# A change to a kernel

A Trainium2 kernel in raw Bass. Each change is traced through the code before it is run; then its result is given, and at the end why.

## The inputs

From the reference program:

~~~python
kernel_name = 'mk_prb_d2_jaxref_r8_5f08c1'
~~~

The reference program's inputs, by name, type and shape:

~~~text
L0_attn_x: float32 [1, 2048, 256]
L0_attn_Wqk: float32 [256, 256]
L0_attn_bqk: float32 [256]
L0_attn_Wv: float32 [256, 256]
L0_attn_bv: float32 [256]
L0_attn_Wu: float32 [256, 256]
L0_attn_bu: float32 [256]
L0_attn_Wo: float32 [256, 256]
L0_attn_bo: float32 [256]
L0_attn_ln_g: float32 [256]
L0_attn_ln_b: float32 [256]
L0_ffn_router_weight: float32 [8, 256]
L0_ffn_sh_gate: float32 [1024, 256]
L0_ffn_sh_up: float32 [1024, 256]
L0_ffn_sh_down: float32 [256, 1024]
L0_ffn_r_gate: float32 [128, 256]
L0_ffn_r_up: float32 [128, 256]
L0_ffn_r_down: float32 [256, 128]
L1_attn_W_q: float32 [256, 256]
L1_attn_W_dkv: float32 [64, 256]
L1_attn_W_uk: float32 [256, 64]
L1_attn_W_uv: float32 [256, 64]
L1_attn_W_o_w: float32 [256, 256]
L1_attn_W_o_b: float32 [256]
L1_ffn_gate_w: float32 [704, 256]
L1_ffn_up_w: float32 [704, 256]
L1_ffn_down_w: float32 [256, 704]
L1_ffn_gate_s: float32 [704]
L1_ffn_up_s: float32 [704]
L1_ffn_down_s: float32 [256]
~~~

## The kernel

This version passes the check below. Parts that the changes do not touch are left out, as marked.

~~~python
from contextlib import ExitStack
import concourse.bass as bass
from concourse import mybir
F32 = mybir.dt.float32
F32R = mybir.dt.float32r
BF16 = mybir.dt.bfloat16
ALU = mybir.AluOpType
ACT = mybir.ActivationFunctionType
AX_X = mybir.AxisListType.X
P = 128
T = 2048
D = 256
HEADS = 16
DH = D // HEADS
BLK = 512
NB = T // BLK
TPB = BLK // P
KD = D // P
INTER = 1024
MS = INTER // P
M0 = MS + 1
NR = 8
LAT = 64
M1 = 6
EPS = 1e-5
PAIRS = HEADS // 2
STACK = 3 * DH
QK_SCALE = 1.0 / DH ** 0.5
HI, LO = 0, 1
PASSES = ((HI, HI), (HI, LO), (LO, HI))
NEG = -1e30
RIGHT = "right"
LEAD, LAG = 12, 2
NSTK = 3
RAW1 = KD * 512 + KD * 264 + KD * D + 2 * KD * M0 * P + M0 * D
RAW2 = KD * D + KD * 2 * LAT + 2 * D + 2 * KD * M1 * P + M1 * D + KD * D
def tally(plan, signals):
    count, table = {}, {}
    for step in plan:
        for name, n in signals[step[0]]:
            count[name] = count.get(name, 0) + n
            table[name, step] = count[name]
    return table
def stage1_plan():
    plan = [("ln", 0), ("w", 0), ("w", 1), ("T", 0, 0), ("T", 0, 1), ("wp", 2), ("proj", 0), ("w", 3), ("proj", 1),
            ("proj", 2), ("w", 4), ("proj", 3), ("w", 5), ("xb", 0)]
    for b in range(NB):
        for i in range(TPB):
            if b:
                plan.append(("proj", TPB * b + i))
            plan += [("ffn", b, 2 * i), ("ffn", b, 2 * i + 1)]
            if i == 1 and b + 1 < NB:
                plan += [("ln", b + 1), ("xb", b + 1)]
        if b + 1 < NB:
            plan += [("T", b + 1, 0), ("ffn", b, MS), ("comb", b), ("kv", b), ("T", b + 1, 1)]
            plan += [("down", TPB * b + i) for i in range(TPB)]
    b = NB - 1
    plan.remove(("ffn", b, 2 * TPB - 1))
    plan += [("kv", b), ("ffn", b, 2 * TPB - 1), ("kvx",), ("qT", 0, 0), ("ffn", b, MS), ("comb", b), ("qT", 0, 1)]
    plan += [("out", 0, 0), ("out", 0, 1)] + [("down", TPB * b + i) for i in range(3)]
    plan += [("oT", 0, 0), ("down", T // P - 1), ("oT", 0, 1), ("wo", 0, 0), ("wo", 0, 1), ("ln2", 0), ("into2",)]
    return plan
SIGNALS1 = {
    "into2": [("ones_set", 2), ("vv_set", 2)], "into3": [("slot_zero", 2)], "spare": [("slot_zero", 4)],
    "w": [("w_hi", 1), ("w_lo", 1)],
    "wp": [("w_hi", 1), ("wp_lo", 1)],
    "ln": [("stats", TPB), ("aggr", TPB), ("vareps", 1), ("rstd", 1), ("ln_done", TPB)],
    "xb": [("xb_done", 1)],
    "T": [("T_done", 1), ("T_hi", 1), ("T_lo", 1)],
    "proj": [("proj_done", 1), ("z_done", 2), ("top_done", 1), ("zrelu", 1), ("act_z", 2), ("q_done", 1), ("zt", 1), ("quv", 2)],
    "ffn": [("gu_done", 1), ("tanh_done", 1), ("w_done", 1), ("h_raw", 1), ("h_hi", 1), ("h_lo", 1)],
    "kv": [("kv_done", 1)],
    "comb": [("gap", 1), ("egap", 1), ("comb_step", 3)],
    "down": [("down_done", 1), ("routed", 1), ("res_done", 1)],
}
def stage2_plan(head):
    def chain(b):
        return {"qT": [("qT", b, 0)], "qT'": [("qT", b, 1)], "out": [("out", b, 0)], "out'": [("out", b, 1)],
                "oT": [("oT", b, 0)], "oT'": [("oT", b, 1)], "wo": [("wo", b, 0)],
                "wo'": [("wo", b, 1), ("ln2", b), ("xb2", b)], "xT": [("xT", b, 0)], "xT'": [("xT", b, 1)]}
    plan = [("xb2", 0), ("xT", 0, 0), ("w2", 0), ("xT", 0, 1), ("w2", 1), ("w2", 2), ("w2", 3), ("w2s",), ("w2p", 5), ("w2", 4)]
    for b in range(NB):
        nxt = chain(b + 1) if b + 1 < NB else dict.fromkeys(chain(0), [])
        plan += [("q", b, 0)] + nxt["qT"]
        if b == 0:
            plan += [("w2d",), ("w2", 6), ("w2p", 7)]
        plan += [("f1", b, 0), ("q", b, 1), ("st", b, 0)] + nxt["qT'"]
        plan += [("f1", b, 1), ("c", b)] + nxt["out"] + nxt["out'"]
        if b == NB - 1:
            plan += [("spare",)]
        plan += [("f1", b, 2), ("k", b, 0), ("f1", b, 3), ("k", b, 1), ("st", b, 1)] + nxt["oT"]
        plan += [("f1", b, 4)] + nxt["oT'"] + nxt["wo"] + [("f1", b, 5)] + nxt["wo'"]
        plan += [("v", b, 0), ("v", b, 1)]
        if b == NB - 1:
            plan += head
        plan += [("d1", b, 0), ("d1", b, 1)] + nxt["xT"] + nxt["xT'"]
    plan += [("into3",)]
    return plan
SIGNALS2 = {
    "w2": [("w2_hi", 1), ("w2_lo", 1)],
    "w2p": [("w2_hi", 1), ("w2p_lo", 1)],
    "w2s": [("scaled", 2)],
    "w2d": [("down_scaled", 1)],
    "kvx": [("kv_raw", 1), ("kv_hi", 1), ("kv_lo", 1), ("ln_halved", 2)],
    "qT": [("T2_done", 1), ("T2_hi", 1), ("T2_lo", 1)],
    "oT": [("T2_done", 1), ("T2_hi", 1), ("T2_lo", 1)],
    "xT": [("T2_done", 1), ("T2_hi", 1), ("T2_lo", 1)],
    "out": [("nat_done", 1), ("o_stats", 2), ("o_aggr", 2), ("o_eps", 1), ("o_rstd", 1), ("o_centred", 1),
            ("o_norm", 2), ("o_gate", 1), ("nat_free", 1)],
    "wo": [("nat_done", 1), ("nat_free", 1)],
    "ln2": [("stats2", TPB), ("aggr2", TPB), ("vareps2", 1), ("rstd2", 1), ("ln2_done", TPB)],
    "xb2": [("xb2_done", 1)],
    "q": [("col_done", 1), ("col_hi", 1), ("col_lo", 1)],
    "k": [("col_done", 1), ("col_hi", 1), ("col_lo", 1)],
    "c": [("col_done", 1), ("col_hi", 1), ("col_lo", 1)],
    "v": [("nat_done", 1), ("nat_free", 1)],
    "f1": [("gu2_done", 1), ("tanh2_done", 1), ("w2_done", 1), ("h2_raw", 1), ("h2_hi", 1), ("h2_lo", 1)],
    "st": [("staged", 16 * 6)],
    "d1": [("nat_done", 1), ("nat_free", 1)],
}
def stage3_plan():
    steps = [(j, p) for j in range(NB) for p in range(PAIRS)]
    maxima, ends, begins, turn = [], [], [], []
    for s in steps:
        begins.append(len(maxima) + 1)
        maxima.append(("ld", *s))
        for n, unit in enumerate((i, c, e) for i in range(TPB) for c in range(s[0] + 1) for e in range(2)):
            maxima.append(("mx", *s, *unit))
            if n == 3:
                maxima += turn
        turn = [("mt", *s)]
        maxima.append(("mr", *s))
        ends.append(len(maxima) + 6)
    maxima += turn
    plan, done, products, extras = [], 0, [], []
    for n, s in enumerate(steps):
        count = TPB * (s[0] + 1)
        for kt in range(count):
            after = ends[n + 1] - ends[n] if n + 1 < len(steps) else 0
            goal = min(len(maxima), ends[n] + LEAD + kt * after // count)
            if n + NSTK < len(steps):
                goal = min(goal, begins[n + NSTK])
            goal = max(done, goal)
            half = max((done + goal) // 2, min(goal, ends[n]))
            plan += maxima[done:half]
            plan.append(("sxd" if kt >= TPB * s[0] else "sx", *s, kt))
            plan += maxima[half:goal]
            done = goal
            products.append(("pv", *s, kt))
            if len(products) > LAG:
                step = products.pop(0)
                plan.append(step)
                if step[3] == TPB * (step[1] + 1) - 1:
                    plan.append(("cx", *step[1:3]))
                    extras.append(("ct", *step[1:3]))
                    if step[2] == PAIRS - 1:
                        extras += [(kind, step[1], i) for i in range(TPB) for kind in ("fa", "fb")]
                elif extras:
                    plan.append(extras.pop(0))
    plan += products + extras
    plan += [("cx", *steps[-1]), ("ct", *steps[-1])] + [(k, NB - 1, i) for i in range(TPB) for k in ("fa", "fb")]
    return plan
SIGNALS3 = {
    "ld": [],
    "mx": [("mx_done", 1), ("mx_red", 1)],
    "mr": [("m_all", 1)],
    "mt": [("m_turned", 1), ("m_neg", 1)],
    "sx": [("s_done", 1), ("p_exp", 1)],
    "sxd": [("s_done", 1), ("p_exp", 1), ("p_masked", 1)],
    "pv": [("pv_done", 1)],
    "cx": [("cx_out", 1)],
    "ct": [("cx_turned", 1), ("cx_rden", 1), ("cx_norm", 2)],
    "fa": [("fin_turned", 1), ("fin_hi", 1), ("fin_lo", 1)],
    "fb": [("fin_done", 1), ("fin_sum", 1)],
}
def build(nc, A, out):
    plan3 = stage3_plan()
    cut = min(plan3.index(("sxd", 0, 0, 0)), plan3.index(("ld", 0, 2)))
    plan = stage1_plan() + stage2_plan(plan3[:cut]) + plan3[cut:]
    at = tally(plan, {**SIGNALS1, **SIGNALS2, **SIGNALS3})
    def before(step, kinds, n=1):
        where = plan.index(step) if step else len(plan)
        for s in reversed(plan[:where]):
            if s[0] in kinds:
                n -= 1
                if n == 0:
                    return s
        return None
    ctx = ExitStack()
    with ctx:
        def sb(name, shape, dt=F32, scope=ctx, side=None):
            return scope.enter_context(nc.sbuf_tensor(name, shape, dt, side=side))
        x = sb("x_res", [P, T // P, D])
        ident = sb("ident", [P, P])
        mvar = sb("mvar", [P, 3, TPB, 2])
        stat = sb("stat", [P, 3, TPB, 6])
        rstd = sb("rstd_c", [P, 3, TPB])
        veps = sb("veps_c", [P, 3, TPB])
        mhalf = sb("mhalf", [P, TPB])
        s12 = ExitStack()
        qn = sb("qn", [P, T // P, D], F32, s12, RIGHT)
        un = sb("un", [P, T // P, D], F32, s12, RIGHT)
        lng = sb("lng", [P, D], F32, s12, RIGHT)
        bdmask = sb("bdmask", [P, P], F32, s12, RIGHT)
        lnb = sb("lnb", [P, D], F32, s12, RIGHT)
        wo0 = sb("wo0", [P, 2, KD, D], F32R, s12, RIGHT)
        kvr = sb("kvr", [P, 2, P], F32, s12, RIGHT)
        kvb = sb("kvb", [P, 2, 2, P], F32R, s12, RIGHT)
        wqv = sb("wqv", [P, 2, KD, 512], F32R, s12, RIGHT)
        xn1 = sb("xn1", [P, TPB, D], F32, s12, RIGHT)
        qT2 = wqv
        on = xn1
        s1, raw_scope = ExitStack(), ExitStack()
        wur = sb("wur", [P, 2, KD, 264], F32R, s1)
        wg = sb("wg", [P, 2, KD, M0 * P], F32R, s1)
        wup = sb("wup", [P, 2, KD, M0 * P], F32R, s1)
        wdn = sb("wdn", [P, 2, M0, D], F32R, s1)
        bias_z = sb("bias_z", [P, 776], F32, s1)
        bo0 = sb("bo0", [P, D], F32, s1)
        xT1 = sb("xT1", [P, 2, KD, BLK], F32R, s1)
        z = sb("z", [P, 2, 776], F32, s1)
        zr = sb("zr", [P, 2, D], F32, s1)
        ez = sb("ez", [P, 2, D], F32, s1)
        tz = sb("tz", [P, 2, 2 * D], F32, s1)
        vn = sb("vn", [P, 2, TPB, D], F32, s1)
        tg1 = sb("tg1", [P, 2, BLK], F32, s1)
        hr1 = sb("hr1", [P, 2, BLK], F32, s1)
        raw1 = sb("raw1", [P, RAW1], F32, raw_scope)
        raw_scope.close()
        hT1 = sb("hT1", [P, 2, M0, BLK], F32R, s1)
        top = sb("top", [P, T // P, 8], F32, s1)
        gate = sb("gate", [P, 4, T // P], F32, s1)
        s1.close()
        s23 = ExitStack()
        vv = sb("vv", [P, T // P, HEADS, 32], F32, s23)
        wo1 = sb("wo1", [P, 2, KD, D], F32R, s23)
        s2, raw2_scope = ExitStack(), ExitStack()
        wq1 = sb("wq1", [P, 2, KD, D], F32R, s2)
        wc1 = sb("wc1", [P, 2, KD, 2 * LAT], F32R, s2)
        wk1 = sb("wk1", [LAT, 2, D], F32R, s2)
        wv1 = sb("wv1", [LAT, 2, D], F32R, s2)
        wg1 = sb("wg1", [P, 2, KD, M1 * P], F32R, s2)
        wu1 = sb("wu1", [P, 2, KD, M1 * P], F32R, s2)
        wd1 = sb("wd1", [P, 2, M1, D], F32R, s2)
        ones_row = sb("ones_row", [HEADS, 2, P], F32, s2)
        gs1 = sb("gs1", [P, M1], F32, s2)
        us1 = sb("us1", [P, M1], F32, s2)
        gus1 = sb("gus1", [P, M1], F32, s2)
        ds1 = sb("ds1", [P, D], F32, s2)
        bo1 = sb("bo1", [P, D], F32, s2)
        xT2 = sb("xT2", [P, 2, KD, BLK], F32R, s2)
        cT = sb("cT", [P, 2, BLK], F32R, s2)
        tg2 = sb("tg2", [P, 2, BLK], F32, s2)
        hr2 = sb("hr2", [P, 2, BLK], F32, s2)
        raw2 = sb("raw2", [P, RAW2], F32, raw2_scope)
        raw2_scope.close()
        qks = sb("qks", [P, 2, 2, BLK], F32R, s2)
        hT2 = sb("hT2", [P, 2, M1, BLK], F32R, s2)
        s2.close()
        s12.close()
        early = ExitStack()
        ks01 = sb("ks01", [P, 2, T], F32R, early, RIGHT)
        qs = sb("qs", [P, NSTK, 2, BLK], F32R, early, RIGHT)
        cmask = sb("cmask", [P, BLK], F32, early, RIGHT)
        junk = sb("junk", [P, 2, BLK], BF16, early, RIGHT)
        mT = sb("mT", [2 * TPB, 2, P], F32R, early, RIGHT)
        mxp = sb("mxp", [P, 2, 2 * TPB, NB], F32, early, RIGHT)
        mall = sb("mall", [P, 2, 2 * TPB], F32, early, RIGHT)
        ks2 = sb("ks2", [P, T], F32R, s23)
        ks = [ks01[:, 0, :], ks01[:, 1, :], ks2[:]]
        pr = sb("pr", [P, 4, 2, BLK], F32, s23)
        cxT = sb("cxT", [P, 2, 2 * P], F32, s23)
        rden = sb("rden", [P, 2, 2, 4], F32, s23)
        cx = sb("cx", [P, 2, TPB, D], F32, s23)
        fT = sb("fT", [P, 2, KD, P], F32R, s23)
        yo = sb("yo", [P, 2, D], F32, s23)
        s23.close()
        early.close()
        bank = [ctx.enter_context(nc.psum_tensor(f"bank{i}", [P, 512], F32)) for i in range(4)]
        pairA = ctx.enter_context(nc.psum_tensor("pairA", [P, 2, 512], F32))
        pairB = ctx.enter_context(nc.psum_tensor("pairB", [P, 2, 512], F32))
        gu = [pairA, pairB]
        scr_q = nc.dram_tensor("scr_q", [HEADS, STACK + 1, T], F32, kind="Internal").ap()
        scr_k = nc.dram_tensor("scr_k", [HEADS, STACK + 1, T], F32, kind="Internal").ap()
        names = {n for sig in (SIGNALS1, SIGNALS2, SIGNALS3) for v in sig.values() for n, _ in v}
        names |= {"x_first", "x_rest", "z_bias_in", "qv_in", "gate_up_in", "down_in", "const_in", "mhalf_set",
                  "small2_in", "large2_in", "vec2_in", "ones_set", "ones_stored", "vv_set", "cmask_in", "ident_in", "slot_zero"}
        names |= {f"stack_in{i}" for i in range(NSTK)} | {f"{n}{i}" for n in ("m_row", "fin_stored") for i in range(2)}
        S = {n: ctx.enter_context(nc.semaphore(n)) for n in sorted(names)}
        def wait(eng, name, step):
            eng.wait_ge(S[name], at[name, step])
        def wait_stacks(eng, j, p):
            s = j * PAIRS + p
            eng.wait_ge(S[f"stack_in{s % NSTK}"], 64 * (s // NSTK + 1))
        def wait_row(eng, s):
            eng.wait_ge(S[f"m_row{s % 2}"], 32 * (s // 2 + 1))
        def last(kind):
            return before(None, (kind,))
        def stage1_over(eng):
            for name, kinds in (("down_done", "down"), ("kv_done", "kv"), ("res_done", "down"), ("h_hi", "ffn"),
                                ("h_lo", "ffn"), ("act_z", "proj"), ("quv", "proj"), ("q_done", "proj"), ("egap", "comb")):
                wait(eng, name, last(kinds))
        def stage2_over(eng):
            for name, kinds in (("nat_done", "d1"), ("nat_free", "d1"), ("col_lo", "k"), ("T2_hi", "xT"), ("T2_lo", "xT"),
                                ("h2_hi", "f1"), ("h2_lo", "f1"), ("o_gate", "out"), ("staged", "st")):
                wait(eng, name, last(kinds))
        def product(pe, out, lhsT, rhs, n, start=True, stop=True):
            steps = [(k, a, b) for k in range(n) for a, b in PASSES]
            for i, (k, a, b) in enumerate(steps):
                mm = pe.matmul(out, lhsT(a, k), rhs(b, k), start=start and i == 0, stop=stop and i == len(steps) - 1)
            return mm
        def tiles(i, w=P):
            return slice(i * w, (i + 1) * w)
        def landing(raw, shapes):
            at, views = 0, []
            for k, n in shapes:
                views.append(raw[:, at:at + k * n].rearrange("p (k n) -> p k n", k=k))
                at += k * n
            return views
        split1 = [wqv, wur, wg, wup, wdn, wo0]
        raw1v = landing(raw1, [(t.shape[2], t.shape[3]) for t in split1])
        scale1 = [1.0, 1.0, 1.0, 1.0, 0.5, 1.0]
        source1 = ["w_qv", "w_ur", "w_gate", "w_up", "w_down", "w_o"]
        arrived1 = [("qv_in", 32)] * 2 + [("gate_up_in", 32)] * 2 + [("down_in", 32)] * 2
        split2 = [wq1, wc1, wk1, wv1, wg1, wu1, wd1, wo1]
        raw2v = landing(raw2, [(KD, D), (KD, 2 * LAT), (1, D), (1, D), (KD, M1 * P), (KD, M1 * P), (M1, D), (KD, D)])
        arrived2 = [("small2_in", 64)] * 4 + [("large2_in", 64)] * 4
        source2 = ["w_q1", "w_c1", "w_k1", "w_v1", "w_gate1", "w_up1", "w_down1", "w_o1"]
        def halves2(i):
            if i in (2, 3):
                return raw2v[i][0:LAT, 0, :], split2[i][:, HI, :], split2[i][:, LO, :]
            return raw2v[i], split2[i][:, HI], split2[i][:, LO]
        bank_kv, bank_T, bank_n = bank[0], bank[1], bank[2:4]
        shared_free = {"T": "T_lo", "qT": "T2_lo", "oT": "T2_lo", "xT": "T2_lo",
                       "mt": "m_neg", "ct": "cx_norm", "fa": "fin_lo", "fb": "fin_sum"}
        nat_free = {"proj": "z_done", "down": "res_done", "out": "nat_free", "wo": "nat_free", "v": "nat_free",
                    "d1": "nat_free", "mx": "mx_red"}
        turn_of = {"down": "down_done", "mx": "mx_done"}
        def nat_bank(step):
            return None if step[0] == "proj" else (at[turn_of.get(step[0], "nat_done"), step] - 1) % 2
        nat_users = {}
        holder = [None, None]
        for s in plan:
            if s[0] in nat_free:
                mine = (0, 1) if nat_bank(s) is None else (nat_bank(s),)
                nat_users[s] = [h for i, h in enumerate(holder) if i in mine and h]
                for i in mine:
                    holder[i] = s
        def wait_nat(pe, step):
            for user in nat_users[step]:
                wait(pe, nat_free[user[0]], user)
        def wait_shared(pe, step):
            prev = before(step, tuple(shared_free))
            if prev:
                wait(pe, shared_free[prev[0]], prev)
        block = ctx.enter_context(nc.Block())
        @block.sync
        def _(sp):
# ... lines 359 to 385 left out
            for step in plan:
                if step[0] == "st":
# ... lines 388 to 390 left out
                    for hf in range(2):
                        for r, part in enumerate(parts):
                            sp.dma_start(scratch[hf * 8:(hf + 1) * 8, tiles(r, DH), tiles(b, BLK)],
                                         qks[:, part, hf, :].bitcast(F32)).then_inc(S["staged"], 16)
                elif step[0] == "ld":
                    _, j, p = step
                    s = j * PAIRS + p
                    if s == 0:
# ... lines 399 to 401 left out
                        sp.dma_start(cmask[:], A["causal"]).then_inc(S["cmask_in"], 16)
                    if s < NSTK:
                        sp.wait_ge(S["slot_zero"], 2 * (s + 1))
                    else:
                        jj, pp = divmod(s - NSTK, PAIRS)
                        wait(sp, "s_done", ("sxd", jj, pp, TPB * (jj + 1) - 1))
                    for e in range(2):
                        sp.dma_start(ks[s % NSTK][64 * e:64 * e + STACK + 1, 0:(j + 1) * BLK].bitcast(F32),
                                     scr_k[2 * p + e, :, 0:(j + 1) * BLK]).then_inc(S[f"stack_in{s % NSTK}"], 16)
                        sp.dma_start(qs[64 * e:64 * e + STACK + 1, s % NSTK, e, :].bitcast(F32),
                                     scr_q[2 * p + e, :, tiles(j, BLK)]).then_inc(S[f"stack_in{s % NSTK}"], 16)
                elif step[0] == "mt":
                    _, j, p = step
                    s = j * PAIRS + p
                    wait(sp, "m_neg", step)
                    for e in range(2):
                        sp.dma_start(qs[64 * e + STACK:64 * e + STACK + 1, s % NSTK, e, :].bitcast(F32),
                                     mT[TPB * e:TPB * (e + 1), s % 2, :].bitcast(F32)).then_inc(S[f"m_row{s % 2}"], 16)
                elif step[0] == "fb":
# ... lines 421 to 426 left out
        def _(pe):
            def turn(psum, src, i):
                return pe.transpose(psum, src, ident[:])
            pe.wait_ge(S["ident_in"], 16)
            scores = 0
            for step in plan:
# ... lines 433 to 466 left out
                elif kind == "kv":
                    b = step[1]
                    for i in range(TPB):
# ... lines 470 to 472 left out
                        for hf in range(2):
                            mm = pe.matmul(bank_kv[:, tiles(hf)], qn[:, n, tiles(hf)], vn[:, b % 2, i, tiles(hf)],
                                           start=(n == 0 and hf == 0), stop=(n == T // P - 1), skip_group_check=True)
                    mm.then_inc(S["kv_done"], 1)
                elif kind == "down":
# ... lines 478 to 563 left out
                elif kind == "mx":
                    _, j, p, i, c, e = step
                    slot = (j * PAIRS + p) % NSTK
                    wait_stacks(pe, j, p)
                    w = BLK if c < j else (i + 1) * P
# ... lines 569 to 577 left out
                elif kind in ("sx", "sxd"):
                    _, j, p, kt = step
                    slot = (j * PAIRS + p) % NSTK
                    off = max(0, kt - TPB * j) * P
                    wait_row(pe, j * PAIRS + p)
                    if scores >= 2:
                        pe.wait_ge(S["p_exp"], scores - 1)
                    for e in range(2):
                        mm = pe.matmul(gu[scores % 2][:, e, off:], ks[slot][:, tiles(kt)], qs[:, slot, e, off:],
                                       start=True, stop=True)
                    mm.then_inc(S["s_done"], 1)
                    scores += 1
                elif kind == "pv":
                    _, j, p, kt = step
                    own = ("sxd" if kt >= TPB * j else "sx", j, p, kt)
                    g = at["s_done", own] - 1
                    off = max(0, kt - TPB * j) * P
                    wait(pe, "p_masked" if own[0] == "sxd" else "p_exp", own)
                    if kt == 0 and (j or p):
                        wait(pe, "cx_out", before(step, ("cx",)))
                    todo = [(e, hf) for hf in range(2) for e in range(2) if off < (hf + 1) * 2 * P]
                    for e, hf in todo:
                        lo = max(off, hf * 2 * P)
                        c = 2 * e + hf
                        mm = pe.matmul(bank[0][32 * c:32 * c + 32, lo - hf * 2 * P:2 * P], vv[:, kt, 2 * p + e, :],
                                       pr[:, g % 4, e, lo:(hf + 1) * 2 * P], start=(kt == 0),
                                       stop=(kt == TPB * j + 2 * hf + 1))
                    mm.then_inc(S["pv_done"], 1)
                elif kind == "ct":
# ... lines 607 to 626 left out
        def _(act):
            for step in plan:
# ... lines 629 to 678 left out
                elif kind in ("qT", "oT", "xT"):
                    _, b, k = step
                    wait(act, "T2_done", step)
                    if kind == "qT" and b == 0:
                        wait(act, "proj_done", last("proj"))
                    to = xT2 if kind == "xT" else qT2
# ... lines 685 to 724 left out
                elif kind in ("sx", "sxd"):
                    _, j, p, kt = step
                    g = at["s_done", step] - 1
                    off = max(0, kt - TPB * j) * P
                    wait(act, "s_done", step)
                    if g >= 4:
# ... lines 731 to 749 left out
        def _(dve):
            def normalise(which, source, to, count, sems, waits):
                stats, aggr, eps, rs, done = sems
                for i in range(count):
                    dve.bn_stats(stat[:, which, i, :], source(i)).then_inc(S[stats], 1)
                dve.wait_ge(S[stats], waits[stats])
                for i in range(count):
                    dve.bn_aggr(mvar[:, which, i, :], stat[:, which, i, :]).then_inc(S[aggr], 1)
                dve.wait_ge(S[aggr], waits[aggr])
                dve.tensor_scalar(veps[:, which, 0:count], mvar[:, which, 0:count, 1], EPS, None, ALU.add)\
                    .then_inc(S[eps], 1)
                dve.wait_ge(S[rs], waits[rs])
                for i in range(count):
                    dve.tensor_scalar(to(i), source(i), mvar[:, which, i, 0:1], rstd[:, which, i:i + 1],
                                      ALU.subtract, ALU.mult).then_inc(S[done[i]], 1)
            def normalise_gain(source, to, gain, bias, count, sems, waits):
                stats, aggr, eps, rs, centred, done = sems
                for i in range(count):
                    dve.bn_stats(stat[:, 1, i, :], source(i)).then_inc(S[stats], 1)
                dve.wait_ge(S[stats], waits[stats])
                for i in range(count):
                    dve.bn_aggr(mvar[:, 1, i, :], stat[:, 1, i, :]).then_inc(S[aggr], 1)
                dve.wait_ge(S[aggr], waits[aggr])
                dve.tensor_scalar(veps[:, 1, 0:count], mvar[:, 1, 0:count, 1], EPS, None, ALU.add).then_inc(S[eps], 1)
                for i in range(count):
                    dve.scalar_tensor_tensor(to(i), source(i), mvar[:, 1, i, 0:1], gain, ALU.subtract, ALU.mult)\
                        .then_inc(S[centred[i]], 1)
                dve.wait_ge(S[rs], waits[rs])
                for name in set(centred):
                    dve.wait_ge(S[name], waits[name])
                for i in range(count):
                    dve.scalar_tensor_tensor(to(i), to(i), rstd[:, 1, i:i + 1], bias, ALU.mult, ALU.add)\
                        .then_inc(S[done], 1)
            def low(out, raw, hi, sem, scale=1.0):
                if scale == 1.0:
                    dve.tensor_tensor(out, raw, hi, ALU.subtract).then_inc(S[sem], 1)
                else:
                    dve.scalar_tensor_tensor(out, raw, scale, hi, ALU.mult, ALU.subtract).then_inc(S[sem], 1)
# ... lines 788 to 1005 left out
        def _(pool):
            pool.memset(mhalf[:], -0.5).then_inc(S["mhalf_set"], 1)
            pool.wait_ge(S["mhalf_set"], 1)
            def power(which, count, sem_in, value, sem_out):
                pool.wait_ge(S[sem_in], value)
                pool.tensor_tensor(rstd[:, which, 0:count], veps[:, which, 0:count], mhalf[:, 0:count], ALU.pow)\
                    .then_inc(S[sem_out], 1)
            for step in plan:
# ... lines 1014 to 1099 left out
                elif kind == "sxd":
                    _, j, p, kt = step
                    g = at["s_done", step] - 1
                    off = (kt - TPB * j) * P
                    square = pr[:, g % 4, :, off:off + P]
                    wait(pool, "p_exp", step)
                    pool.affine_select(out=square, in_=square, compare_op=ALU.is_ge, fill=0.0, base=0,
                                       pattern=[[0, 2], [1, P]], channel_multiplier=-1).then_inc(S["p_masked"], 1)
def kernel(**inputs):
# ... lines 1109 to 1112 left out
    def padded(w, axis):
        pad = [(0, 0)] * w.ndim
        pad[axis] = (0, M1 * P - w.shape[axis])
        return np.pad(w, pad)
# ... lines 1117 to 1149 left out
    for name, value in laid.items():
        value = np.ascontiguousarray(value)
        arrays[f"in_{name}"] = value
        aps[name] = nc.dram_tensor(f"in_{name}", value.shape, mybir.dt.from_np(value.dtype), kind="ExternalInput").ap()
    out = nc.dram_tensor("out_y", (T, D), F32, kind="ExternalOutput").ap()
# ... lines 1155 to 1158 left out
~~~

## The check

Each version is built for the chip and then run in the instruction-level simulator with its race detector on. The run must end, and the outputs must be finite and agree with the reference within bounds. A version can fail by a data race, a semaphore race, a deadlock, NaN or inf, wrong values, a read of memory that it has not written, or a refusal by the build. The simulator fills memory that was never written with NaN and refuses most reads of bytes that still belong to an earlier tile.

## Change 1, to the kernel above

~~~diff
--- before.py
+++ after.py
@@ -121,9 +121,10 @@
 def stage3_plan():
     steps = [(j, p) for j in range(NB) for p in range(PAIRS)]
     maxima, ends, begins, turn = [], [], [], []
-    for s in steps:
+    for n, s in enumerate(steps):
         begins.append(len(maxima) + 1)
-        maxima.append(("ld", *s))
+        if n < NSTK:
+            maxima.append(("ld", *s))
         for n, unit in enumerate((i, c, e) for i in range(TPB) for c in range(s[0] + 1) for e in range(2)):
             maxima.append(("mx", *s, *unit))
             if n == 3:
@@ -144,6 +145,8 @@
             half = max((done + goal) // 2, min(goal, ends[n]))
             plan += maxima[done:half]
             plan.append(("sxd" if kt >= TPB * s[0] else "sx", *s, kt))
+            if kt == count - 1 and n + NSTK < len(steps):
+                plan.append(("ld", *steps[n + NSTK]))
             plan += maxima[half:goal]
             done = goal
             products.append(("pv", *s, kt))
~~~

### Trace

1. Diff, in order.
   - Hunk 1a: `for n, s in enumerate(steps)` adds a loop index. The inner `for n, unit` reuses the name.
   - Hunk 1b: `("ld", *s)` enters `maxima` only for the first three steps. `begins` and `ends` keep their `+ 1` and `+ 6`.
   - Hunk 2: the `ld` of step n+3 goes into the plan directly after the last `sxd` of step n. Touched: `ks`, `qs` slot s % 3, semaphores `stack_in0..2`, and the waits on `s_done`.

2. Does the reused `n` break the test? `if n < NSTK` runs before the inner loop, and the outer `enumerate` rebinds `n` on each trip. Steps 0, 1, 2 keep their `ld`. Hunk 2 supplies steps 3 to 31 from n = 0 to 28. Every `ld` occurs once, so this closes.

3. Positions in `maxima`, where j = 0 has 4·1·2 = 8 `mx` per step.
   - Step 0: `ld` 0, `mx` 1-8, `mr` 9. begins[0] = 1, ends[0] = 16.
   - Step 1: `ld` 10, `mx` 11-14, `mt` 15, `mx` 16-19, `mr` 20. begins[1] = 11, ends[1] = 27.
   - Step 2: `ld` 21, `mx` 22-25, `mt` 26, `mx` 27-30, `mr` 31. begins[2] = 22, ends[2] = 38.
   - Step 3: no `ld`; `mx` 32-35, `mt` 36. begins[3] = 32 + 1 = 33.
   The old list had the `ld` at 32, so the bound 33 admitted that `ld` and no `mx`. The bound 33 now admits entry 32, which is `("mx", 0, 3, 0, 0, 0)`.

4. Does the goal reach 33 before the new `ld`? For n = 0, count = 4 and after = 27 - 16 = 11.
   - kt = 0: goal = 16 + 12 = 28; half = max(14, 16) = 16.
   - kt = 1: goal = 28 + 11 // 4 = 30.
   - kt = 2: goal = 28 + 22 // 4 = 33, cap 33; half = max(31, 16) = 31. The plan gets entry 30, then `("sxd", 0, 0, 2)`, then entries 31 and 32.
   - kt = 3: goal = min(36, 33) = 33. Nothing remains to place; `("sxd", 0, 0, 3)` is appended and then `("ld", 0, 3)`.
   The order is therefore sxd(0,0,2), mr(0,2), mx(0,3,0,0,0), sxd(0,0,3), ld(0,3).

5. What does the early `mx` wait for? On the tensor queue `wait_stacks(pe, j, p)` has s = 3, so `eng.wait_ge(S["stack_in0"], 64 * (3 // 3 + 1))` asks for 128. `ld(0,0)` adds four times 16, which is 64. The other 64 come only from `ld(0,3)`, since slots 1 and 2 use other semaphores.

6. What does `ld(0,3)` wait for? On the sync engine s = 3 is not below `NSTK`, and `divmod(0, 8)` gives jj = 0, pp = 0. The line `wait(sp, "s_done", ("sxd", jj, pp, TPB * (jj + 1) - 1))` names sxd(0,0,3). Its increment is `mm.then_inc(S["s_done"], 1)` on the last matmul of that step, later in the tensor engine's program than the wait in step 5.

7. Could that later matmul overtake? The wait is an instruction of the tensor engine's own stream, ahead of sxd(0,0,3). The Trainium skill's TensorE page limits reordering to weight loads pulled ahead and keeps matmuls in program order. No other line raises `s_done` except `sx`/`sxd`, and those before this point total three, for kt 0 to 2, against the four wanted. The cycle is closed: tensor waits on sync's loads, sync waits on the tensor's fourth score product.

8. Does anything fail earlier? `cut` takes the smaller index; `sxd(0,0,0)` is at 16 and `ld(0,2)` is at 21 or later, so `cut` is 16 and the head is unchanged. `SIGNALS3["ld"]` is empty, so `tally` stays consistent. `ends[2]` = 38 now sits one entry past `mt(0,2)` at 36, so the turned maximum is still placed by the time `half` is honoured. The transfers use the same slots, shapes and offsets, and the write-after-read wait on the final score product is kept, so no new unordered access appears before the stall. Parts of the `mx` and `sxd` branches are left out, but the printed waits alone form the cycle.

9. Is it limited to n = 0? For n = 1 the cap begins[4] = 43 likewise admits the first `mx` of step 4. The stall at step 3 is met first.

10. Forecast: stages 1 and 2 run, then the tensor engine stops at mx(0,3,0,0,0) with `stack_in0` at 64 of 128, while the sync engine waits for `s_done` at 3 of 4. This holds on every schedule; the expected result is a deadlock.

Verdict before the run: it deadlocks (chance of passing: 2 in 100).

### Result

The version deadlocked.

~~~text
DeadlockException: Deadlock detected!
simulate(): machine quiescent with 18 timeline(s) still parked — deadlock:
  core 0 I-11118: parked on SemWait { wait: SyncWait { sync_type: semaphore, id: 155, ant_name: Some("mx_done"), wait_mode: sem_ge_imm, wait_value: Some(25), wait_reg: None }, receive_overhead_ns: 11 }
  core 0 I-13297: parked on SemWait { wait: SyncWait { sync_type: semaphore, id: 168, ant_name: Some("p_exp"), wait_mode: sem_ge_imm, wait_value: Some(4), wait_reg: None }, receive_overhead_ns: 35 }
  core 0 I-202: parked on SemWait { wait: SyncWait { sync_type: semaphore, id: 179, ant_name: Some("s_done"), wait_mode: sem_ge_imm, wait_value: Some(4), wait_reg: None }, receive_overhead_ns: 0 }
[cut]
~~~

## Trying a fix

Trace steps 4 to 7 found this deadlock. In the message, mx_done 25 is mx(0,3,0,0,0), after three steps of eight; s_done 4 and p_exp 4 belong to sxd(0,0,3). The cut list shows no stack_in0. The stale `+ 1` and `+ 6` need recounting.

~~~diff
--- before.py
+++ after.py
@@ -123,5 +123,5 @@
     maxima, ends, begins, turn = [], [], [], []
     for n, s in enumerate(steps):
-        begins.append(len(maxima) + 1)
+        begins.append(len(maxima))
         if n < NSTK:
             maxima.append(("ld", *s))
@@ -132,5 +132,5 @@
         turn = [("mt", *s)]
         maxima.append(("mr", *s))
-        ends.append(len(maxima) + 6)
+        ends.append(len(maxima) + 5 + (len(begins) < NSTK))
     maxima += turn
     plan, done, products, extras = [], 0, [], []
~~~

The cap at `begins[3]` becomes 32, so mx(0,3,0,0,0) follows ld(0,3); later steps behave alike. `ends[2]` becomes 37, just past mt(0,2) at 36, so each row still precedes its scores. Uncapped tail steps reach only loads already planned. Slot reuse still waits on `s_done`. The remaining risk is a left-out line that depends on the shifted order of maxima, which seems small. Chance of passing: 93 in 100.

The patched version passed the check.

The run confirms the cure: the load and its waiting `mx` no longer cross, and nothing of the change is given up; the patched version was not run on a chip. The `ends` hunk was not tested alone and is not proven necessary. In the printed code `ends` sets `after`, `goal` and `half`. The old 38 already covered mt(0,2), so the recount only keeps `ends` just past the `mt` inside the next step's entries, as before the change.

## Why change 1 failed

In-order queues with crossed waits deadlock: the code's waits give the cycle, and the skill's TensorE page keeps matmuls in program order. Before the change, the `+ 1` admitted only the `ld` standing first in its step's entries, so no `mx` of that step could stand ahead of the score product that its load waits for. A chip would likely hang too, since the debugging page lists unsatisfiable semaphore waits as a cause (not run).

The trace in hindsight. The forecast was right and the cause is the real one: step 3 found the stale `+ 1`, step 4 showed that the goal reaches 33, and steps 5 to 7 closed the cycle. Step 8 noted left-out parts of the `mx` and `sxd` branches; the result shows that nothing in them breaks the cycle or fails earlier. Step 9's repeat of the fault at step 4 was never reached; in the patched version the cap there is 42, which excludes that `mx`.

To carry over. When entries are moved out of a list that a static schedule slices by index, recompute each offset that had counted them. Then check, at each use of a recycled slot, that neither the load nor anything ahead of it in its own queue waits on work queued behind the load's waiter.
